# A change to a kernel

A Trainium2 kernel in raw Bass. Each change is traced through the code before it is run; then its result is given, and at the end why.

## The inputs

From the reference program:

~~~python
kernel_name = 'mk_macaron_d1_jaxref_r8_bceeae'
_drawn_inputs = setup_inputs
def setup_inputs(seed: int=0):
    np.random.seed(seed)
    _w = jnp.asarray
    def _L0_attn_setup():
        import jax, jax.numpy as jnp
        import numpy as np
        B, S, E, H = (2, 256, 128, 16)
        D = E // H
        key = jax.random.key(seed)
        ks = jax.random.split(key, 5)
        return {'hidden_states': jax.random.normal(ks[0], (B, S, E), dtype=jnp.float32), 'c_attn_w': jax.random.normal(ks[1], (E, 3 * E), dtype=jnp.float32) * 0.02, 'c_attn_b': jax.random.normal(ks[2], (3 * E,), dtype=jnp.float32) * 0.02, 'c_proj_w': jax.random.normal(ks[3], (E, E), dtype=jnp.float32) * 0.02, 'c_proj_b': jax.random.normal(ks[4], (E,), dtype=jnp.float32) * 0.02}
    _L0_attn_in = _L0_attn_setup()
    def _L0_ffn_setup():
        import jax, jax.numpy as jnp
        import numpy as np
        H, I, E_ROUTED, TOP_K = (128, 352, 7, 2)
        B, S = (4, 256)
        def _expert(h, g, u, d):
            return jnp.einsum('...i,hi->...h', jax.nn.silu(h @ g.T) * (h @ u.T), d)
        key = jax.random.key(seed)
        ks = jax.random.split(key, 10)
        sc = 0.02
        return {'x': jax.random.normal(ks[0], (B, S, H), dtype=jnp.float32), 'sg': jax.random.normal(ks[1], (I, H), dtype=jnp.float32) * sc, 'su': jax.random.normal(ks[2], (I, H), dtype=jnp.float32) * sc, 'sd': jax.random.normal(ks[3], (H, I), dtype=jnp.float32) * sc, 'rg': jax.random.normal(ks[4], (E_ROUTED, I, H), dtype=jnp.float32) * sc, 'ru': jax.random.normal(ks[5], (E_ROUTED, I, H), dtype=jnp.float32) * sc, 'rd': jax.random.normal(ks[6], (E_ROUTED, H, I), dtype=jnp.float32) * sc, 'wr': jax.random.normal(ks[7], (E_ROUTED, H), dtype=jnp.float32) * sc, 'rb': jnp.zeros((E_ROUTED,), dtype=jnp.float32)}
    _L0_ffn_in = _L0_ffn_setup()
    _d = {'L0_attn_hidden_states': _L0_attn_in['hidden_states'], 'L0_attn_c_attn_w': _L0_attn_in['c_attn_w'], 'L0_attn_c_attn_b': _L0_attn_in['c_attn_b'], 'L0_attn_c_proj_w': _L0_attn_in['c_proj_w'], 'L0_attn_c_proj_b': _L0_attn_in['c_proj_b'], 'L0_ffn_sg': _L0_ffn_in['sg'], 'L0_ffn_su': _L0_ffn_in['su'], 'L0_ffn_sd': _L0_ffn_in['sd'], 'L0_ffn_rg': _L0_ffn_in['rg'], 'L0_ffn_ru': _L0_ffn_in['ru'], 'L0_ffn_rd': _L0_ffn_in['rd'], 'L0_ffn_wr': _L0_ffn_in['wr'], 'L0_ffn_rb': _L0_ffn_in['rb']}
    _x0 = _d['L0_attn_hidden_states']
    _d['L0_attn_hidden_states'] = jax.random.normal(jax.random.fold_in(jax.random.key(seed), 1), (2, 1024, 128), dtype=_x0.dtype)
    del _x0
    return _d
def setup_inputs(seed=0):
    import zlib
    import numpy as np
    out = dict(_drawn_inputs(seed))
    spreads = {'L0_ffn_rb': (0.0, 0.8)}
    factors = {'L0_attn_c_attn_w': 8.0,
     'L0_attn_c_attn_b': 8.0,
     'L0_attn_c_proj_w': 8.0,
     'L0_attn_c_proj_b': 2.77,
     'L0_ffn_sg': 5.527,
     'L0_ffn_su': 5.253,
     'L0_ffn_sd': 5.278,
     'L0_ffn_rg': 8.0,
     'L0_ffn_ru': 8.0,
     'L0_ffn_rd': 8.0,
     'L0_ffn_wr': 8.0}
    for name, (base, spread) in spreads.items():
        noise = np.random.default_rng([zlib.crc32(name.encode()), seed]).standard_normal(out[name].shape)
        drawn = base * np.exp(spread * noise) if base else spread * noise
        out[name] = jnp.asarray(drawn.astype(out[name].dtype))
    for name, factor in factors.items():
        out[name] = (out[name] * factor).astype(out[name].dtype)
    return out
~~~

## The kernel

This version passes the check below. Parts that the changes do not touch are left out, as marked.

~~~python
from contextlib import ExitStack
import numpy as np
import concourse.bass as bass
from concourse import mybir
F32 = mybir.dt.float32
F32R = mybir.dt.float32r
BF16 = mybir.dt.bfloat16
ALU = mybir.AluOpType
ACT = mybir.ActivationFunctionType
AX = mybir.AxisListType
P = 128
BATCH, SEQ, EMB = 2, 1024, 128
HEADS, HDIM = 16, 8
TOKENS = BATCH * SEQ
TT = TOKENS // P
CHUNK = 512
NCH = TOKENS // CHUNK
TPC = CHUNK // P
HID, ROUTED = 352, 7
# ... lines 20 to 23 left out
GROUPS = BATCH * HEADS // 4
GPB = GROUPS // BATCH
KT = SEQ // P
NGATE = 8
def at(start, n):
    return slice(start, start + n) if isinstance(start, int) else bass.ds(start, n)
HT = [(0, P), (P, P), (2 * P, HID - 2 * P)]
GH, GL, UH, UL, DN = 0, HID, 2 * HID, 3 * HID, 4 * HID
WCOLS = 4 * HID + 3 * EMB
ACOLS = 3 * P
NJ = (2 * TOKENS + ROUTED * (P - 1)) // P
SPAN = 2 * TT
SPARES = TOKENS + NJ * P
HALF = TT // 2
PARTS = [(0, HALF), (HALF, TT)]
# ... lines 39 to 42 left out
REGION = TOKENS + P
# ... lines 44 to 50 left out
JOBS = [[("s", t) for t in range(b)] + [("r", j) for j in range(NJ)] + [("s", t) for t in range(b, TT)]
# ... lines 52 to 60 left out
def at_bank(f, q):
    return AT_BANKS[q % 2 if ONE_AT[f] <= q < ONE_AT_AGAIN[f] else 0]
# ... lines 63 to 72 left out
ROW = EMB + 2
ID, CODE = EMB, EMB + 1
# ... lines 75 to 88 left out
PRODUCTS = [(kt, 0) for kt in range(TPC)] + [(kt, 1) for kt in range(KT)]
NPV = len(PRODUCTS)
# ... lines 91 to 104 left out
def probs_places():
    places, end = [], 0
# ... lines 107 to 112 left out
PROBS_AT = probs_places()
# ... lines 114 to 133 left out
                [("max", 1, n) for n in range(1, LEAD)]
LOOPED = GROUPS - 2
# ... lines 136 to 142 stand in the diff
def count(p, u, each, more):
    return p * (3 * each) + (u * each + more)
def loads(p, u, d):
    return p + ((u + d) // 3 + 1)
G_BANK, U_BANK, Y_BANK, Z_BANK, R_BANK = (0, 2), (1, 3), 4, 6, 7
# ... lines 148 to 152 left out
          [(w, slice(x0, x1)) for w in ("g", "u") for x0, x1 in ((1, 4), (4, EXPERTS))]
SHARED_WEIGHTS = 2
# ... lines 155 to 162 stand in the diff
N_CONST2 = 6
N_SPARES = 4
# ... lines 165 to 170 left out
def place_memory(K, ctx):
    def sem(name):
        return ctx.enter_context(K.nc.semaphore(name))
    def sb(name, shape, dt=F32, scope=ctx):
        return scope.enter_context(K.nc.sbuf_tensor(name, shape, dt))
    K.z_dram = [K.nc.dram_tensor(f"z_rows{f}", (SORTED, ROW), F32, kind="Internal").ap() for f in range(2)]
    K.y_dram = [K.nc.dram_tensor(f"y_rows{f}", (SPARES + 2 * TOKENS, EMB), F32, kind="Internal").ap() for f in range(2)]
    K.q_dram = K.nc.dram_tensor("q_stack", (GROUPS * 4, 32, SEQ), F32, kind="Internal").ap()
    K.k_dram = K.nc.dram_tensor("k_stack", (GROUPS * 4, 32, SEQ), F32, kind="Internal").ap()
    K.out_tiles = K.result.rearrange("b (t p) e -> p (b t) e", p=P)
    K.x = sb("x", [P, TT, EMB])
    with ExitStack() as s:
        K.wall = sb("wall", [P, EXPERTS * WCOLS], F32R, scope=s)
    K.wall_f = sb("wall_f", [P, EXPERTS * WCOLS])
    K.small = {}
# ... lines 186 to 188 left out
    K.rw = sb("rw", [P, 2 * NGATE], F32R)
    K.ident = sb("ident", [P, P])
    K.ident_b = sb("ident_b", [P, P], BF16)
    K.mask_b = sb("mask_b", [P, P], BF16)
    K.b_q = sb("b_q", [P, 1])
    K.b_k = sb("b_k", [P, 1])
    K.b_qk = sb("b_qk", [P, 1])
    K.b_v = sb("b_v", [P, EMB])
    K.b_p = sb("b_p", [P, EMB])
    K.rb_row = sb("rb_row", [P, NGATE])
    K.rank = sb("rank", [P, NGATE])
    K.rank_i = sb("rank_i", [P, NGATE], mybir.dt.int32)
    K.lane_i = sb("lane_i", [P, 1], mybir.dt.int32)
    K.lane = sb("lane", [P, 1])
    K.stats = sb("stats", [P, NCH, TPC, 6])
    K.mv = sb("mv", [P, NCH, TPC, 2])
    K.var_e = sb("var_e", [P, NCH, TPC])
    K.half_neg = sb("half_neg", [P, TPC])
    K.rstd = sb("rstd", [P, NCH, TPC])
    K.m_neg = sb("m_neg", [P, NCH, TPC])
    K.mr_neg = sb("mr_neg", [P, NCH, TPC])
    K.z0 = sb("z0", [P, TPC, EMB])
    K.before_b = sb("before_b", [P, P], BF16)
    K.ones_b = sb("ones_b", [P, P], BF16)
    K.tile0 = sb("tile0", [P, NJ])
    K.ids = sb("ids", [P, TT])
    K.again = sb("again", [P, NGATE, TT])
    K.zero = sb("zero", [P, ROW])
    K.w = sb("w", [P, 2, TT])
    K.region = sb("region", [P, NGATE])
    K.spare = sb("spare", [P, NJ])
    K.rows_at = sb("rows_at", [P, NJ], mybir.dt.int32)
    K.d_run = sb("d_run", [P, NGATE * TT])
    K.d_cnt = sb("d_cnt", [P, N_CNT, NGATE])
    K.d_used = sb("d_used", [P, 1 + NGATE])
    K.pad_at = sb("pad_at", [P, ROUTED], mybir.dt.int32)
    K.to_row = sb("to_row", [P, NJ], mybir.dt.int32)
    K.slots = sb("slots", [P, SPAN], mybir.dt.int32)
    K.e_row = sb("e_row", [P, NJ])
    K.id_row = sb("id_row", [P, NJ])
    K.w_at = sb("w_at", [P, NJ], mybir.dt.int32)
    with ExitStack() as s:
        zt = [sb(f"zt_{part}", [P, TOKENS], F32R, scope=s) for part in ("h", "l")]
        with ExitStack() as s2:
            K.silu = sb("silu", [P, 2, HID], scope=s2)
            K.act = sb("act", [P, 2, ACOLS], scope=s2)
            K.at = sb("at", [P, 2, ACOLS], scope=s2)
            sb("gap3", [P, 2, ACOLS], scope=s2)
            with ExitStack() as s3:
                yc1 = sb("yc1", [P, 2, 2, TPC, EMB], scope=s3)
            K.zs_h = sb("zs_h", [P, 2, CHUNK], F32R, scope=s2)
            K.zs_l = sb("zs_l", [P, 2, CHUNK], F32R, scope=s2)
            K.ys = sb("ys", [P, RING_Y, EMB], scope=s2)
            K.idle = sb("idle", [P, PAUSE], BF16, scope=s2)
            K.col_i = sb("col_i", [P, 2 * NJ + TT], mybir.dt.int32, scope=s2)
            K.region_i = sb("region_i", [P, NGATE], mybir.dt.int32, scope=s2)
            sb("gap0", [P, 28], scope=s2)
            K.zg_late = sb("zg_late", [P, NJ - FIRST, ROW], scope=s2)
            z1 = sb("z1", [P, TPC, EMB], scope=s2)
            K.zg_early = sb("zg_early", [P, FIRST, ROW], scope=s2)
            K.zrow = [sb("zrow", [P, TT, ROW], scope=s2), None]
            sb("gap1", [P, 20], scope=s2)
            with ExitStack() as s3:
                K.nat = {w: sb(f"nat_{w}", [P, EXPERTS, HID], scope=s3) for w in ("g", "u")}
                K.nat_attn = sb("nat_attn", [P, 3 * EMB], scope=s3)
                K.nat_proj = sb("nat_proj", [P, EMB], scope=s3)
                K.nat_route = sb("nat_route", [P, NGATE], scope=s3)
                rows = sb("rows", [32, 2, CHUNK], scope=s3)
                K.rows0, K.rows1 = rows[:, 0, :], rows[:, 1, :]
            with ExitStack() as s3:
# ... lines 259 to 268 left out
                with ExitStack() as s4:
# ... lines 270 to 273 left out
                    K.ao_f = sb("ao_f", [P, 2, CHUNK], scope=s4)
# ... lines 275 to 281 left out
                    K.r_sel = sb("r_sel", [P, 2 * TT * NGATE], BF16, scope=s4)
                    K.d_pos = sb("d_pos", [P, NGATE * TT], scope=s4)
                    K.d_slot = sb("d_slot", [P, TT], scope=s4)
                    K.d_end = K.ao_f[:, 1, 0:LISTS[1][1] * SEGS]
                    K.d_raw = sb("d_raw", [P, 4, LISTS[1][1]], scope=s4)
                    K.d_start = sb("d_start", [P, SEGS + 1], scope=s4)
                    K.d_stop = sb("d_stop", [P, SEGS], scope=s4)
                    K.d_seg = sb("d_seg", [P, 3, SEGS], scope=s4)
    with ExitStack() as s:
        K.zrow[1] = sb("zrow_late", [P, TT, ROW], scope=s)
    zrows = [[rows[:, c * TPC:(c + 1) * TPC, 0:EMB] for c in range(NCH)] for rows in K.zrow]
    K.z = [zrows[0], [K.z0[:, :, :], z1[:, :, :]] * 2, zrows[1]]
    with ExitStack() as s:
        sb("below_yc0", [P, 15616], scope=s)
        yc0 = sb("yc0", [P, 2, 2, TPC, EMB], scope=s)
    K.yc = [(yc0, yc1)[c // 2][:, c % 2] for c in range(NCH)]
    with ExitStack() as s:
        K.o_all = sb("o_all", [P, GROUPS + 1, KT, 32], scope=s)
        K.probs = sb("probs", [P, 4 * PROBS], scope=s)
        K.vg = sb("vg", [P, KT, 4, 32], scope=s)
        K.queries = [None, None, sb("queries2", [P, SEQ], F32R, scope=s)]
        K.ot = sb("ot", [P, 2, CHUNK], scope=s)
        K.queries[0] = sb("queries0", [P, SEQ], F32R, scope=s)
        K.v_all = sb("v_all", [P, GROUPS, KT, 32], scope=s)
        K.queries[1] = sb("queries1", [P, SEQ], F32R, scope=s)
        K.rsum = sb("rsum", [P, 16, 1], scope=s)
        K.mxp = sb("mxp", [P, 4, KT, PER_HEAD], scope=s)
        K.nmax = sb("nmax", [P, 4, KT], scope=s)
        K.mm_hl = sb("mm_hl", [P, 2, 4, KT], F32R, scope=s)
        K.m_rows = sb("m_rows", [64, P], F32R, scope=s)
    K.psum = ctx.enter_context(K.nc.psum_tensor("psum", [P, 8, CHUNK], F32))
    K.ld = {n: sem(f"ld_{n}") for n in ("shared", "g", "u", "d", "small", "bias", "const", "out")}
    K.ld_x = [sem(f"ld_x{b}") for b in range(BATCH)]
    K.passed = sem("passed")
    K.consts = sem("consts")
    K.w_hi, K.w_lo = sem("w_hi"), sem("w_lo")
    K.sw_hi, K.sw_lo = sem("sw_hi"), sem("sw_lo")
    K.padded, K.blank, K.cleared, K.padded0 = sem("padded"), sem("blank"), sem("cleared"), sem("act_padded")
    K.wiped, K.ranked = sem("wiped"), sem("ranked")
    K.NS = [{n: sem(f"n{k}_{n}") for n in
                  ("bn", "mv", "rstd", "z", "tr", "hi", "lo")} for k in range(3)]
    K.RS = {n: sem(f"r_{n}") for n in ROUTE_STEPS}
    K.FF = [{n: sem(f"f{k}_{n}") for n in
                 ("up", "silu", "act", "tr", "at", "down", "yev", "ids", "zt", "zhi", "zlo", "mix", "weighted")} for k in range(2)]
    K.z_sc = [sem(f"z_sc{h}") for h in range(2)]
    K.spares, K.given = sem("spares"), sem("given")
    K.numbered, K.rows_known = sem("numbered"), sem("rows_known")
    K.blank_rows = [sem(f"blank_rows{f}") for f in range(2)]
    K.z_ld = [sem(f"z_ld{b}") for b in range(len(BATCHES))]
    K.y_st = [sem(f"y_st{v}") for v in range(RING_Y)]
    K.y_ld = [sem(f"y_ld{c}") for c in range(NCH)]
    K.consts2 = sem("consts2")
    K.rested, K.rests = sem("rested"), 0
    K.A = {n: sem(f"a_{n}") for n in
            ("qk", "q", "qf", "qh", "ql", "v", "vev", "vb",
             "ring", "taken", "mm", "sp", "ex", "mk", "pv", "oev", "vg", "ready", "nm", "rs", "og", "otr", "oh", "ol", "op", "bp", "xup")}
    K.q_st = [sem(f"q_st{c}") for c in range(NCH)]
    K.q_first = sem("q_first")
    K.k_st = [sem(f"k_st{c}") for c in range(NCH)]
    K.ld_k = [sem(f"ld_k{u}") for u in range(3)]
    K.ld_r = [sem(f"ld_r{u}") for u in range(3)]
def rows_of(K, js):
    if js.start < FIRST:
        return K.zg_early[:, js, :]
    return K.zg_late[:, js.start - FIRST:js.stop - FIRST, :]
def bank(K, n):
    return K.psum[:, n, :]
# ... lines 349 to 352 left out
def norm_stats_dve(K, k, c):
# ... lines 354 to 356 left out
    if c > 1 and k > 0:
        e.wait_ge(K.NS[k]["z"], c - 1)
    for t in range(TPC):
        e.bn_stats(K.stats[:, v, t, :], K.x[:, c * TPC + t, :]).then_inc(K.NS[k]["bn"], 1)
    e.wait_ge(K.NS[k]["bn"], TPC * (c + 1))
    for t in range(TPC):
        ins = e.bn_aggr(K.mv[:, v, t, :], K.stats[:, v, t, :])
    ins.then_inc(K.NS[k]["mv"], 1)
def norm_rstd_pool(K, k, c):
    e, v = K.nc.gpsimd, norm_place(k, c)
    e.wait_ge(K.NS[k]["mv"], c + 1)
    done = K.NS[k]["rstd"]
    e.tensor_scalar(K.var_e[:, v, :], K.mv[:, v, :, 1], LN_EPS, None, ALU.add).then_inc(done, 1)
    if z_on_act(k, c):
        e.tensor_scalar(K.m_neg[:, v, :], K.mv[:, v, :, 0], -1.0, None, ALU.mult).then_inc(done, 1)
        e.wait_ge(done, 4 * c + 2)
        e.tensor_tensor(K.rstd[:, v, :], K.var_e[:, v, :], K.half_neg[:, :], ALU.pow).then_inc(done, 1)
        e.wait_ge(done, 4 * c + 3)
        e.tensor_tensor(K.mr_neg[:, v, :], K.m_neg[:, v, :], K.rstd[:, v, :], ALU.mult).then_inc(done, 1)
    else:
# ... lines 377 to 383 stand in the diff
    if k == 0 and c == 2:
        e.wait_ge(K.NS[k]["z"], 2)
    if c > 1 and k == 1:
        e.wait_ge(K.NS[k]["tr"], c - 1)
    for t in range(TPC):
        ins = e.activation(K.z[k][c][:, t, :], K.x[:, c * TPC + t, :], ACT.Identity, bias=K.mr_neg[:, v, t:t + 1],
                           scale=K.rstd[:, v, t:t + 1])
    ins.then_inc(K.NS[k]["z"], 1)
def norm_z_dve(K, k, c):
# ... lines 393 to 399 stand in the diff
                              K.rstd[:, v, t:t + 1], ALU.subtract, ALU.mult)
    ins.then_inc(K.NS[k]["z"], 1)
def norm_tr_pe(K, k, c):
    e = K.nc.tensor
    if k == 1 and c == 0:
        e.wait_ge(K.FF[0]["at"], ONE_AT_AGAIN[0])
    elif k == 1:
# ... lines 407 to 414 stand in the diff
    elif c > 1:
        e.wait_ge(K.NS[k]["lo"], c - 1)
    for t in range(TPC):
        ins = e.transpose(bank(K, n_bank(k, c))[:, t * P:(t + 1) * P], K.z[k][c][:, t, :], K.ident[:, :])
    ins.then_inc(K.NS[k]["tr"], 1)
def norm_hi_act(K, k, c):
    K.nc.scalar.wait_ge(K.NS[k]["tr"], c + 1)
    K.nc.scalar.copy(K.zt_h[k][:, c * CHUNK:(c + 1) * CHUNK], bank(K, n_bank(k, c))).then_inc(K.NS[k]["hi"], 1)
def norm_lo_dve(K, k, c):
    cols = slice(c * CHUNK, (c + 1) * CHUNK)
    K.nc.vector.wait_ge(K.NS[k]["hi"], c + 1)
    K.nc.vector.tensor_tensor(K.zt_l[k][:, cols], bank(K, n_bank(k, c)), K.zt_h[k][:, cols].bitcast(F32), ALU.subtract)\
     .then_inc(K.NS[k]["lo"], 1)
def part_of(f, c):
    return next(h for h, (t0, t1) in enumerate(PARTS) if t0 <= c * TPC < t1)
def logits_pe(K, f, k, c):
# ... lines 431 to 433 left out
    e.wait_ge(K.NS[k]["lo"], c + 1)
    if f == 1 and c == 0:
        e.wait_ge(K.A["taken"], RING_LAST + 1)
    if f == 0 and c == 2:
        e.wait_ge(K.RS["slot"], routed(0, 0, "slot", 1))
# ... lines 439 to 442 left out
        ins = e.matmul(dst[:, 0:NGATE], zl, K.rw[:, 0:NGATE], start=False, stop=True, skip_group_check=True)
    ins.then_inc(K.RS["log"], 1)
ROUTE_STEPS = {"log": NCH, "biased": 1, "step": 12, "apart": 1, "tanh": 1, "w": 2, "pos": 1, "cnt": 13, "slot": 5, "at": 8}
def routed(f, h, name, n):
    return (2 * f + h) * ROUTE_STEPS[name] + n
def logits_done(f, h):
    return f * NCH + PARTS[h][1] // TPC
def chosen(K, f, h):
    t0, t1 = PARTS[h]
    flat = K.r_sel[:, 2 * t0 * NGATE:2 * t1 * NGATE]
    return flat.rearrange("p (r t e) -> p r t e", r=2, e=NGATE)
def router_logits_dve(K, f, h):
    e, s, (t0, t1) = K.nc.vector, K.RS, PARTS[h]
# ... lines 456 to 459 left out
    logits = bank(K, R_BANKS[f][h])[:, t0 * 2 * NGATE:t1 * 2 * NGATE].rearrange("p (t e) -> p t e", e=2 * NGATE)
    e.tensor_tensor(r_log, logits[:, :, 0:NGATE], K.rb_row[:, :].unsqueeze(1).to_broadcast([P, n, NGATE]),
                    ALU.add).then_inc(s["biased"], 1)
    e.wait_ge(s["biased"], routed(f, h, "biased", 1))
    e.tensor_tensor(r_log, r_log, logits[:, :, NGATE:], ALU.add).then_inc(s["step"], 1)
def router_dve(K, f, h, part):
    e, s, (t0, t1) = K.nc.vector, K.RS, PARTS[h]
    n, ts = t1 - t0, slice(t0, t1)
    code = K.zrow[f][:, ts, CODE]
    r_log, r_c, r_w = (v[:, ts, :] for v in (K.r_log, K.r_c, K.r_w))
    r_m, r_p2, sel = K.r_m[:, ts], K.r_p2[:, ts], chosen(K, f, h)
    def wide_of(v):
        return v.unsqueeze(2).to_broadcast([P, n, NGATE])
# ... lines 473 to 476 left out
        e.tensor_reduce(r_m, r_log, AX.X, ALU.max).then_inc(s["step"], 1)
        return
    e.wait_ge(s["step"], routed(f, h, "step", 2))
    e.tensor_tensor(r_c, r_log, wide_of(r_m), ALU.is_equal).then_inc(s["step"], 1)
    e.wait_ge(s["step"], routed(f, h, "step", 3))
    e.tensor_tensor(r_c, r_c, rank, ALU.mult).then_inc(s["step"], 1)
    e.wait_ge(s["step"], routed(f, h, "step", 4))
    e.tensor_reduce(code, r_c, AX.X, ALU.max).then_inc(s["step"], 1)
    e.wait_ge(s["step"], routed(f, h, "step", 5))
    e.tensor_tensor(sel[:, 0], r_c, wide_of(code), ALU.is_equal).then_inc(s["step"], 1)
    e.wait_ge(s["step"], routed(f, h, "step", 6))
    e.scalar_tensor_tensor(r_w, sel[:, 0], MASKED, r_log, ALU.mult, ALU.add).then_inc(s["step"], 1)
    e.wait_ge(s["step"], routed(f, h, "step", 7))
    e.tensor_reduce(r_p2, r_w, AX.X, ALU.max).then_inc(s["step"], 1)
    e.wait_ge(s["step"], routed(f, h, "step", 8))
    e.tensor_tensor(r_c, r_w, wide_of(r_p2), ALU.is_equal).then_inc(s["step"], 1)
    e.tensor_tensor(K.r_d[:, ts], r_m, r_p2, ALU.subtract).then_inc(s["apart"], 1)
    e.wait_ge(s["step"], routed(f, h, "step", 9))
    e.tensor_tensor(r_c, r_c, rank, ALU.mult).then_inc(s["step"], 1)
    e.wait_ge(s["apart"], routed(f, h, "apart", 1))
    e.wait_ge(s["step"], routed(f, h, "step", 10))
    e.tensor_reduce(r_m, r_c, AX.X, ALU.max).then_inc(s["step"], 1)
    e.wait_ge(s["step"], routed(f, h, "step", 11))
    e.tensor_tensor(sel[:, 1], r_c, wide_of(r_m), ALU.is_equal).then_inc(s["step"], 1)
def weights_tanh_act(K, f):
    K.nc.scalar.wait_ge(K.RS["apart"], routed(f, 1, "apart", 1))
    K.nc.scalar.activation(K.r_t[:, :], K.r_d[:, :], ACT.Tanh, scale=0.5).then_inc(K.RS["tanh"], 1)
# ... lines 504 to 521 left out
FIRST_HALF, FIRST_AT, ROUNDED, ROUNDED_UP, TILED, ENDS, TAKEN, JUMPS, TOTAL, PADS = range(N_CNT)
# ... lines 523 to 601 left out
def lists_dve(K, f, h, part):
    e, s = K.nc.vector, K.RS
    segments, ends_of, jumps_of = ((ROUTED, cnt(K, ENDS, ROUTED), cnt(K, JUMPS, ROUTED)),
# ... lines 605 to 646 left out
def weight(wall, base, col, n):
    if isinstance(base, int):
        return wall[:, base + col:base + col + n]
    return wall[:, WCOLS + col:ROUTED * WCOLS + col + n][:, bass.ds(base, n)]
def up_pe(K, f, q, base):
    e, s = K.nc.tensor, K.FF[f]
    kind, n = JOBS[f][q]
# ... lines 654 to 665 left out
    if f == 1 and q == 0:
        e.wait_ge(K.RS["slot"], routed(f, 0, "slot", 1))
    if f == 1 and q == 1:
        e.wait_ge(K.A["taken"], RING_END)
# ... lines 670 to 674 left out
    ins.then_inc(s["up"], 1)
def act_tr_pe(K, f, q):
# ... lines 677 to 682 left out
    if q >= 2:
        e.wait_ge(s["at"], q - 1 if ONE_AT[f] < q < ONE_AT_AGAIN[f] else q)
    elif q:
        e.wait_ge(s["at"], q)
    if q == ONE_AT[f]:
        e.wait_ge(K.RS["slot"], routed(f, 1, "slot", 1))
# ... lines 689 to 691 left out
def down_pe(K, f, q, base):
# ... lines 693 to 695 left out
    elif f == 0 and q == BEFORE[f]:
        e.wait_ge(K.ld["d"], 16)
    e.wait_ge(s["at"], q + 1)
    e.wait_ge(s["yev"], q)
    for k in range(3):
        ins = e.matmul(bank(K, Y_BANK)[:, 0:EMB], K.at[:, q % 2, k * P:(k + 1) * P], weight(K.wall_f, base, DN + k * EMB, EMB),
                       start=(k == 0), stop=(k == 2), skip_group_check=True)
    ins.then_inc(s["down"], 1)
def rows_loaded(f, b):
    return 16 * (f + 1) * BATCHES[b][1]
def rows_tr_pe(K, f, b):
# ... lines 707 to 716 left out
def load_place(K, f, j):
    if j in (0, WHOLE):
        K.nc.tensor.wait_ge(K.RS["at"], routed(f, 0 if j == 0 else 1, "at", 8))
# ... lines 720 to 748 left out
def silu_act(K, f, q):
    e, s = K.nc.scalar, K.FF[f]
    e.wait_ge(s["up"], q + 1)
    e.activation(silu_of(K, f, q), bank(K, G_BANK[up_bank(f, q)])[:, 0:HID], ACT.Silu).then_inc(s["silu"], 1)
def at_act(K, f, q):
    e, s = K.nc.scalar, K.FF[f]
    e.wait_ge(s["tr"], q + 1)
    if q >= 2:
        e.wait_ge(s["down"], q - 1)
    e.copy(K.at[:, q % 2, :], bank(K, at_bank(f, q))[:, 0:ACOLS]).then_inc(s["at"], 1)
def rows_hi_act(K, f, b):
    e, s = K.nc.scalar, K.FF[f]
    j0, n = BATCHES[b]
    e.wait_ge(s["zt"], b + 1)
    if b >= 2:
        e.wait_ge(s["up"], BEFORE[f] + BATCHES[b - 1][0])
    e.copy(K.zs_h[:, b % 2, 0:n * P], bank(K, Z_BANK)[:, 0:n * P]).then_inc(s["zhi"], 1)
# ... lines 766 to 780 left out
def act_dve(K, f, q):
    e, s = K.nc.vector, K.FF[f]
    e.wait_ge(s["silu"], q + 1)
    if q >= 2:
        e.wait_ge(s["tr"], q - 1)
    act, silu, up = K.act[:, q % 2, 0:HID], silu_of(K, f, q), bank(K, U_BANK[up_bank(f, q)])[:, 0:HID]
    e.tensor_tensor(act, silu, up, ALU.mult).then_inc(s["act"], 1)
# ... lines 788 to 806 left out
def yev_dve(K, f, q):
    e, s = K.nc.vector, K.FF[f]
    kind, n = JOBS[f][q]
# ... lines 810 to 863 left out
def ffn_dve(K, f):
    for step in range(NQ + 2):
# ... lines 866 to 878 left out
        for what, c in BEHIND_DVE[f].get(step, ()):
            late_dve(K, f, what, c)
PAUSE = 3 * P
def sort_pool(K, f, g):
    e, (r, t) = K.nc.gpsimd, divmod(g, TT)
    e.indirect_dma_start(K.z_dram[f], bass.IndirectOffsetOnAxis(ap=K.slots[:, g:g + 1], axis=0),
                         K.zrow[f][:, t, :], None).then_inc(K.z_sc[t // HALF], 16)
    if g % TT > 0:
        pause_pool(K, f == 1 and t < HALF)
def pause_pool(K, in_attention=False):
    rested_pool(K)
    where = K.queries[2][:, 0:PAUSE].bitcast(F32) if in_attention else K.idle[:, :]
# ... lines 891 to 900 left out
def sort_part_pool(K, f, h, first=0, last=SPAN):
    e, (t0, t1) = K.nc.gpsimd, PARTS[h]
    if first == 0:
        if f == 1:
            e.wait_ge(K.blank_rows[f], 16 * FILLS * LOOPED)
        e.wait_ge(K.numbered, 2 * f + h + 1)
        e.wait_ge(K.NS[2 * f]["z"], t1 // TPC)
        e.wait_ge(K.RS["slot"], routed(f, h, "slot", 5))
    for g in [r * TT + t for t in range(t0, t1) for r in range(2)][first:last]:
        sort_pool(K, f, g)
def scatters_pool(K, f):
    for j in range(NJ):
        if j == BATCHES[BATCH_OF[j]][0]:
            K.nc.gpsimd.wait_ge(K.FF[f]["ids"], 3 * BATCH_OF[j] + 3)
# ... lines 915 to 923 left out
def pads_sp(K):
    e = K.nc.sync
    e.wait_ge(K.RS["cnt"], routed(0, 1, "cnt", 4))
    _, rows = K.nc.values_load_multi_w_load_instructions(
# ... lines 928 to 931 left out
def rows_load_sp(K, f):
    e = K.nc.sync
    for b, (j0, n) in enumerate(BATCHES):
# ... lines 935 to 939 left out
        _, rows = K.nc.values_load_multi_w_load_instructions(
# ... lines 941 to 968 left out
def start_sp(K):
# ... lines 970 to 984 left out
    def rows(dram, a, b):
# ... lines 986 to 989 left out
def blank_extra_sp(K):
    rows = K.z_dram[0][ROUTED * REGION:, :].rearrange("(p a) c -> p a c", p=P)
# ... lines 992 to 1011 left out
def start_pool(K):
# ... lines 1013 to 1022 left out
    e.iota(K.rank_i[:, :], pattern=[[-1, NGATE]], base=NGATE, channel_multiplier=0).then_inc(K.blank, 1)
# ... lines 1024 to 1038 left out
    e.tensor_copy(K.ids[:, :], K.col_i[:, 2 * NJ:]).then_inc(K.given, 1)
# ... lines 1040 to 1049 left out
    e.memset(K.silu[:, :, :], 0.0).then_inc(K.consts2, 1)
    e.wait_ge(K.given, N_GIVEN)
    ids_pool(K, 0, 0)
    ids_pool(K, 0, 1)
    pad_pool(K, 0)
    e.sem_inc(K.consts2, 1)
def ids_pool(K, f, h):
    t0, t1 = PARTS[h]
    K.nc.gpsimd.tensor_copy(K.zrow[f][:, t0:t1, ID], K.ids[:, t0:t1]).then_inc(K.numbered, 1)
def pad_pool(K, f):
    if f == 1:
        K.nc.gpsimd.wait_ge(K.A["pv"], GROUPS * NPV)
    K.nc.gpsimd.memset(K.act[:, :, HID:], 0.0).then_inc(K.padded0, 1)
WIPES = 8
# ... lines 1064 to 1071 left out
def keys_clear(K, u):
    for p in range(0, P, GROUPS * 4):
        K.nc.sync.dma_start(K.keys[u][p:p + GROUPS * 4, :, :].bitcast(F32), K.q_dram[:, 0:4, :]).then_inc(K.cleared, 16)
def keys_cleared(n):
    return 16 * n * P // (GROUPS * 4)
def query_weights_pe(K):
# ... lines 1078 to 1080 left out
    e.wait_ge(K.NS[0]["lo"], 2)
# ... lines 1082 to 1085 left out
def weights_act(K):
# ... lines 1087 to 1089 left out
    for w, src in small_sources(K):
        e.copy(K.small[w + "h"][:, :], src).then_inc(K.sw_hi, 1)
    e.copy(K.rw[:, 0:NGATE], K.nat_route[:, :]).then_inc(K.sw_hi, 1)
# ... lines 1093 to 1098 left out
def weights_of(K, m):
    w, part = WEIGHTS[m]
    wall = K.wall[:, :].rearrange("p (x c) -> p x c", c=WCOLS)
    hi, lo = (GH, GL) if w == "g" else (UH, UL)
# ... lines 1103 to 1244 left out
def slot(K, u, d, n):
    return bank(K, SLOTS[((u + d) * NU + n) % 3])
def probs_of(K, n):
    at, size = 4 * PROBS_AT[n], 4 * width(*PRODUCTS[n])
# ... lines 1249 to 1319 left out
def ring_dve(K, what, d, n, p, u, r, r_bank, start=False):
    e = K.nc.vector
    e.wait_ge(K.A["ring"], r + 1)
    if what == "max":
# ... lines 1324 to 1327 left out
        e.tensor_reduce(K.mxp[:, heads[0]:heads[-1] + 1, i, which], scores, AX.X, ALU.max).then_inc(K.A["taken"], 1)
        if n == NMAX - 1:
            e.wait_ge(K.A["taken"], r + 1)
# ... lines 1331 to 1337 left out
    elif what == "mrow":
        if not start:
            e.wait_ge(K.ld_r[(u + d - 1) % 3], 32 * loads(p, u, d - 1))
        e.tensor_copy(K.m_rows[32 * n:32 * n + 32, :], bank(K, r_bank)[0:32, 0:P]).then_inc(K.A["taken"], 1)
    else:
        b = bank(K, r_bank).rearrange("p (m c) -> p m c", c=32)
        e.wait_ge(K.A["taken"], r)
# ... lines 1345 to 1347 left out
        e.tensor_tensor(dst, b[:, :, 0:HDIM], K.rsum[:, :, :].to_broadcast([P, 16, HDIM]), ALU.mult)\
         .then_inc(K.A["taken"], 1)
def dve_body(K, p, u, kind):
    for k, (what, d, n) in enumerate(RINGS[kind]):
        for step, c in EARLY_DVE.get((kind, k), ()):
# ... lines 1353 to 1358 stand in the diff
    e.memset(K.mxp[:, :, :, :], MASKED).then_inc(K.A["nm"], 1)
    for r, (what, d, n) in enumerate(RING_PROLOGUE):
        for step, c in SECOND_DVE.get(r, ()):
            late_dve(K, 0, step, c)
        ring_dve(K, what, d, n, 0, 0, r, RING[r % len(RING)], start=True)
# ... lines 1364 to 1369 left out
def unit_act(K, p, u, d, n):
# ... lines 1371 to 1375 left out
    if n == FIRST_UNIT[product] and freed > 0:
        e.wait_ge(K.A["pv"], freed)
# ... lines 1378 to 1380 left out
def oev_act(K, p, u, kind, half):
    e = K.nc.scalar
    e.wait_ge(K.A["pv"], count(p, u, NPV, HALF_DONE[half]))
# ... lines 1384 to 1388 left out
    e.copy(K.ot[:, half, :], bank(K, O_BANK)).then_inc(K.A["oev"], 1)
# ... lines 1390 to 1416 left out
def vg_pool(K, p, u):
    e = K.nc.gpsimd
    if p or u:
        e.wait_ge(K.A["pv"], count(p, u, NPV, 0))
# ... lines 1421 to 1427 stand in the diff
        if what == "m":
            mask_pool(K, p, u, masks)
            masks += 1
        elif what == "v":
            vg_pool(K, p, u)
        elif what == "n":
            norm_rstd_pool(K, 2, norms)
# ... lines 1435 to 1440 stand in the diff
def outputs_pool(K):
    e = K.nc.gpsimd
    e.wait_ge(K.FF[0]["yev"], NQ)
    e.wait_ge(K.NS[1]["tr"], NCH)
# ... lines 1445 to 1449 left out
def attn_pool(K):
    e = K.nc.gpsimd
    e.wait_ge(K.NS[1]["z"], NCH)
    e.wait_ge(K.A["vb"], NCH)
# ... lines 1454 to 1519 left out
def proj_tr_pe(K, c):
# ... lines 1521 to 1528 stand in the diff
    ins.then_inc(K.A["otr"], 1)
def proj_mm(K, c):
    e, u = K.nc.tensor, c % 2
    e.wait_ge(K.A["ol"], c + 1)
    for t in range(TPC):
        tc = slice(t * P, (t + 1) * P)
        ins = three(K, e, bank(K, PM_BANK[c])[:, tc], (K.ao_h[:, u, tc], K.ao_l[:, u, tc]), (K.small["ph"][:, :], K.small["pl"][:, :]))
    ins.then_inc(K.A["op"], 1)
def gather_act(K, c):
# ... lines 1538 to 1551 stand in the diff
    if c >= 2:
        e.wait_ge(K.A["op"], c - 1)
    e.copy(K.ao_h[:, u, :], bank(K, PT_BANK[c])).then_inc(K.A["oh"], 1)
def proj_lo_dve(K, c):
    e, u = K.nc.vector, c % 2
    e.wait_ge(K.A["oh"], c + 1)
    e.tensor_tensor(K.ao_l[:, u, :], bank(K, PT_BANK[c]), K.ao_h[:, u, :].bitcast(F32), ALU.subtract).then_inc(K.A["ol"], 1)
def proj_x_dve(K, c):
# ... lines 1560 to 1562 left out
    e.tensor_tensor(xc, xc, bank(K, PM_BANK[c]).rearrange("p (t e) -> p t e", e=EMB), ALU.add).then_inc(K.A["xup"], 1)
def proj_bias_pool(K, c):
    xc = K.x[:, c * TPC:(c + 1) * TPC, :]
# ... lines 1566 to 1601 stand in the diff
    elif step == "proj":
        proj_mm(K, c)
    elif step == "norm_tr":
        norm_tr_pe(K, 2, c)
    elif step == "logits":
# ... lines 1607 to 1655 left out
def late_dve(K, f, step, c):
    if step == "proj_lo":
        proj_lo_dve(K, c)
    elif step == "x":
        K.nc.vector.wait_ge(K.A["bp"], c + 1)
        proj_x_dve(K, c)
    elif step == "stats":
        K.nc.vector.wait_ge(K.A["xup"], c + 1)
        norm_stats_dve(K, 2, c)
    elif step == "z":
        norm_z_dve(K, 2, c)
    elif step == "lo0":
        norm_lo_dve(K, 0, c)
    elif step == "query":
        query_weights_dve(K)
    elif step == "small":
        weights_small_dve(K)
    elif step == "weights_lo":
        weights_lo_dve(K, c)
    elif step == "norm_lo":
        norm_lo_dve(K, 2, c)
    elif step == "router":
        router_dve(K, f, *c)
    elif step == "places":
        places_dve(K, f, c)
    elif step == "lists":
        lists_dve(K, f, *c)
    elif step == "segments":
        segments_dve(K, f, c)
    elif step == "weights":
        weights_dve(K, f)
    elif step == "mix":
        mix_dve(K, f, c)
        mix_rest_dve(K, f, c)
    elif step == "mix_first":
        mix_dve(K, f, c)
    elif step == "mix_rest":
        mix_rest_dve(K, f, c)
    elif step == "n_stats":
        norm_stats_dve(K, 1, c)
    elif step == "n_lo":
        norm_lo_dve(K, 1, c)
    else:
        q_dve(K, c)
def build(nc, tokens, attn_w, attn_b, proj_w, proj_b, gate_s, up_s, down_s, gate_r, up_r, down_r,
# ... lines 1701 to 1707 left out
    with ExitStack() as ctx:
# ... lines 1709 to 1766 left out
        def _(e):
# ... lines 1768 to 1773 left out
            e.wait_ge(K.NS[1]["z"], 2)
# ... lines 1775 to 1785 left out
            v_bias_pool(K, 2)
            v_bias_pool(K, 3)
# ... lines 1788 to 1798 stand in the diff
        def _(e):
            for c in range(NCH):
# ... lines 1801 to 1816 left out
def laid_out(name, a):
# ... lines 1818 to 1823 left out
    elif name in ("ffn_sd", "ffn_rd"):
        rows = np.moveaxis(a.reshape(-1, EMB, HID), -1, 0)
# ... lines 1826 to 1842 left out
~~~

## The check

Each version is built for the chip and then run in the instruction-level simulator with its race detector on. The run must end, and the outputs must be finite and agree with the reference within bounds. A version can fail by a data race, a semaphore race, a deadlock, NaN or inf, wrong values, a read of memory that it has not written, or a refusal by the build. The simulator fills memory that was never written with NaN and refuses most reads of bytes that still belong to an earlier tile. The race detector takes semaphore waits and drains, with what follows from them, as order. Queue order serves between TensorE's matmuls and transposes, except in the row-tile case below; on another engine it does not order a compute instruction's write after an earlier compute instruction's read, whatever the distance. It also counts as data races, when nothing orders them, two engines on one PSUM bank and 32-partition quadrant, reads included; two matmuls from different row tiles of one tiling mode into one bank and quadrant; and two Pool instructions in which different Q7 cores both read or both write the same 16 partitions, the cores being counted from each operand's start partition. A wait on an engine's compute instruction covers its earlier compute instructions. Most reads of SBUF or PSUM bytes last written under another tensor's name are refused, padding included.

## Change 1, to the kernel above

~~~diff
--- before.py
+++ after.py
@@ -136,7 +136,7 @@
 LOOP3 = LOOPED // 3
 LOOP, LAST_BUT_ONE, LAST = 0, 1, 2
 RINGS = [ring_of_body(True, True), ring_of_body(True, False), ring_of_body(False, False)]
-ORDERS = ['RURUURURURRaaaaRURURRRUURRaURURURURUURRURURURaaURRURURURURUURURUURaaaaaRURURURURRURURURURUUR', 'RURURURUURRaaaaRRURRUURURRaURURURURUURRURRUURUaURRURUaUUERUURUEUaaaaaUUUEUUURUEUUU', 'RUUaUUEUUaaaUEUEUUaUUEUUUaUUUUEUaUUUaUUURUUaaEaaW']
+ORDERS = ['RURUURURURRaaaaRURURRRUURRaURURURURUURRURURURaaURRURURURURUURURUURaaaaaRURURURURRURURURURUUR', 'RURURURUURRaaaaRRURRUURURRaURURURURUURRURRUURUaURRURUaUUERUURUEUaaaaaUUUEUUURUEUUU', 'RUUaUUEUUaaaUEUEUUaUUREUUUaUUEUUEUaUEUUaUUUUUaaEaaW']
 RINGN = len(RINGS[LOOP])
 RING0 = [len(RING_PROLOGUE), len(RING_PROLOGUE), len(RING_PROLOGUE) + len(RINGS[LAST_BUT_ONE]) - RINGN]
 RING_END = RING0[LAST] + RINGN * (GROUPS - 1) + len(RINGS[LAST])
@@ -155,8 +155,8 @@
 ROUTED_WEIGHTS = list(range(SHARED_WEIGHTS, len(WEIGHTS)))
 RING_LAST = RING0[LAST] + RINGN * (GROUPS - 1)
 EARLY_BANKS = [RING[(RING_LAST + k) % len(RING)] for k in range(3)]
-PT_BANK = [EARLY_BANKS[0], EARLY_BANKS[1], 6, 7]
-PM_BANK = [EARLY_BANKS[0], EARLY_BANKS[1], 6, 7]
+PT_BANK = [EARLY_BANKS[0], EARLY_BANKS[1], EARLY_BANKS[2], 6]
+PM_BANK = PT_BANK
 LATE_N_BANK = [EARLY_BANKS[2], EARLY_BANKS[1], 7, 6]
 R_BANKS = [[R_BANK, R_BANK], [EARLY_BANKS[0], R_BANK]]
 N_CONST = 6
@@ -377,7 +377,7 @@
         e.wait_ge(done, 4 * c + 1)
         e.tensor_tensor(K.rstd[:, v, :], K.var_e[:, v, :], K.half_neg[:, :], ALU.pow).then_inc(done, 3)
 def z_on_act(k, c):
-    return c != 1 if k == 0 else k == 1 or c == 2
+    return c != 1 if k == 0 else k == 1 or c == 3
 def norm_z_act(K, k, c):
     e, v = K.nc.scalar, norm_place(k, c)
     e.wait_ge(K.NS[k]["rstd"], 4 * c + 4)
@@ -393,7 +393,7 @@
     e, v = K.nc.vector, norm_place(k, c)
     e.wait_ge(K.NS[k]["rstd"], 4 * c + 4)
     e.wait_ge(K.NS[k]["mv"], c + 1)
-    if c == 3 or k == 0:
+    if k == 0:
         e.wait_ge(K.NS[k]["z"], c)
     for t in range(TPC):
         ins = e.tensor_scalar(K.z[k][c][:, t, :], K.x[:, c * TPC + t, :], K.mv[:, v, t, 0:1],
@@ -407,8 +407,10 @@
         e.wait_ge(*((K.FF[0]["zlo"], len(BATCHES)) if c == 1 else (K.FF[0]["act"], NQ)))
     elif k == 2 and c == 0:
         e.wait_ge(K.A["taken"], RING_LAST)
+    elif k == 2 and c == 2:
+        e.wait_ge(K.RS["slot"], routed(1, 0, "slot", 1))
     elif k == 2:
-        e.wait_ge(K.A["xup"], (2, 4, 4)[c - 1])
+        e.wait_ge(K.A["xup"], c + 1)
     e.wait_ge(K.NS[k]["z"], c + 1)
     if k == 0 and c == 3:
         e.wait_ge(K.NS[k]["lo"], c)
@@ -1353,6 +1355,8 @@
             late_dve(K, 1, step, c)
         number = count(p, u, RINGN, RING0[kind] + k)
         ring_dve(K, what, d, n, p, u, number, RING[number % len(RING)])
+    for step, c in EARLY_DVE.get((kind, len(RINGS[kind])), ()):
+        late_dve(K, 1, step, c)
 def attn_dve(K):
     e = K.nc.vector
     e.memset(K.mm_hl[:, :, :, :].bitcast(F32), 0.0).then_inc(K.A["mm"], 1)
@@ -1421,7 +1425,7 @@
     src = K.v_all[:, at(count(p, u, 1, 0), 1), :, :].rearrange("p g t (j c) -> p (g t j) c", c=HDIM)
     dst = K.vg[:, :, :, :].rearrange("p t j c -> p (t j) c")[:, :, 0:HDIM]
     e.tensor_copy(dst, src).then_inc(K.A["vg"], 1)
-LAST_POOL = "vmnmimnmmssmmm"
+LAST_POOL = "vmnmimnmgmsmmmn"
 def pool_body(K, p, u, kind):
     masks, norms, sorted_at = 0, 0, 0
     for what in LAST_POOL if kind == LAST else "v" + KT * "m":
@@ -1435,6 +1439,8 @@
             norms += 1
         elif what == "i":
             ids_pool(K, 1, 0)
+        elif what == "g":
+            gather_pool(K)
         else:
             sort_part_pool(K, 1, 0, sorted_at, sorted_at + 1)
             sorted_at += 1
@@ -1521,8 +1527,8 @@
     e, u = K.nc.tensor, c % 2
     if c < 2:
         e.wait_ge(K.A["taken"], RING_LAST + c + 1 - len(RING))
-    else:
-        e.wait_ge(K.A["ol"], c - 1)
+    elif c == 2:
+        e.wait_ge(K.NS[2]["lo"], 1)
     e.wait_ge(K.A["og"], c + 1)
     for t in range(TPC):
         ins = e.transpose(bank(K, PT_BANK[c])[:, t * P:(t + 1) * P], K.ao_f[:, u, t * P:(t + 1) * P], K.ident[:, :])
@@ -1538,14 +1544,19 @@
     e, b, u = K.nc.scalar, c // 2, c % 2
     if c == 0:
         e.wait_ge(K.A["taken"], RING0[LAST_BUT_ONE] + RINGN * (GROUPS - 2))
-    if c == 2:
-        e.wait_ge(K.A["taken"], RING_END)
-    elif c == 3:
+    if c == 3:
         e.wait_ge(K.A["taken"], RING_END + 1)
-    if c >= 2:
-        e.wait_ge(K.A["otr"], c - 1)
+        e.wait_ge(K.A["og"], 3)
+        e.wait_ge(K.A["otr"], 2)
     src = K.o_all[:, 1 + b * GPB:1 + (b + 1) * GPB, TPC * (c % 2):TPC * (c % 2) + TPC, :]
     e.copy(K.ao_f[:, u, :].rearrange("p (t g m) -> p g t m", g=GPB, m=32), src).then_inc(K.A["og"], 1)
+def gather_pool(K):
+    e = K.nc.gpsimd
+    e.wait_ge(K.A["taken"], RING_END)
+    e.wait_ge(K.A["og"], 2)
+    e.wait_ge(K.A["otr"], 1)
+    e.tensor_copy(K.ao_f[:, 0, :].rearrange("p (t g m) -> p g t m", g=GPB, m=32), K.o_all[:, 1 + GPB:1 + 2 * GPB, 0:TPC, :])\
+     .then_inc(K.A["og"], 1)
 def proj_act(K, c):
     e, u = K.nc.scalar, c % 2
     e.wait_ge(K.A["otr"], c + 1)
@@ -1566,36 +1577,36 @@
     K.nc.gpsimd.tensor_tensor(xc, xc, K.b_p[:, :].unsqueeze(1).to_broadcast([P, TPC, EMB]), ALU.add)\
      .then_inc(K.A["bp"], 1)
 EARLY_PE = [(), (("proj_tr", 0), ("proj_tr", 1), ("proj", 0), ("proj", 1)),
-            (("norm_tr", 0), ("norm_tr", 1), ("logits", 0), ("logits", 1), ("places", 0), ("up", 0))]
+            (("norm_tr", 0), ("norm_tr", 1), ("logits", 0), ("logits", 1), ("proj_tr", 2), ("places", 0), ("proj", 2), ("up", 0))]
 OEV_BEHIND = ((0, 14), (0, 37))
 EARLY_ACT = {(LAST_BUT_ONE, 0, 13): (("gather", 0),), (LAST_BUT_ONE, 0, 18): (("gather", 1),),
              (LAST_BUT_ONE, 0, 34): (("proj", 0),), (LAST_BUT_ONE, 0, 37): (("proj", 1),),
-             (LAST, 0, 13): (("norm_hi", 0),), (LAST, 0, 17): (("norm_hi", 1),), (LAST, 0, 37): (("silu", 0),)}
+             (LAST, 0, 13): (("norm_hi", 0),), (LAST, 0, 17): (("norm_hi", 1),), (LAST, 0, 25): (("proj", 2),), (LAST, 0, 37): (("silu", 0),)}
 EARLY_DVE = {(LAST_BUT_ONE, len(RINGS[LAST_BUT_ONE]) - 1): (("proj_lo", 0), ("proj_lo", 1)),
              (LAST, 0): (("x", 0), ("stats", 0), ("x", 1), ("stats", 1), ("z", 0), ("z", 1)),
-             (LAST, 1): (("norm_lo", 0), ("norm_lo", 1), ("router", (0, 0)), ("router", (0, 1)), ("places", 0),
-                         ("segments", 0), ("lists", (0, 0)), ("lists", (0, 1)), ("lists", (0, 2)), ("lists", (0, 3)))}
+             (LAST, 1): (("norm_lo", 0), ("norm_lo", 1)),
+             (LAST, 2): (("router", (0, 0)), ("router", (0, 1)), ("proj_lo", 2), ("places", 0), ("segments", 0), ("x", 2),
+                         ("stats", 2), ("lists", (0, 0)), ("lists", (0, 1)), ("lists", (0, 2)), ("lists", (0, 3)), ("z", 2))}
 FRONT_PE = {10: (("places", 1),), 47: (("n_tr", 0),), 48: (("q", 0),), 50: (("n_tr", 1),), 51: (("q", 1),)}
 BETWEEN_ACT = [{0: (("query", 0), ("hi0", 2)), 1: (("hi0", 3),), 48: (("q", 0),), 51: (("q", 1),)}, {}]
 BEHIND_ACT = [{**{2 * k + 2: (("weights", m),) for k, m in enumerate(ROUTED_WEIGHTS)},
                20: (("tanh", 0),), 42: (("weigh", 0),), 44: (("weigh", 1),), 45: (("n_z", 0),), 46: (("n_hi", 0),),
                47: (("n_z", 1),), 49: (("n_hi", 1),)},
-              {2: (("z", 2),), 3: (("norm_hi", 2), ("norm_hi", 3)), 20: (("tanh", 0),), 39: (("weigh", 0),), 41: (("weigh", 1),), 52: (("results", 1),)}]
+              {2: (("z", 3),), 3: (("norm_hi", 3),), 20: (("tanh", 0),), 39: (("weigh", 0),), 41: (("weigh", 1),), 52: (("results", 1),)}]
 FRONT_DVE = {0: (("router", (0, 0)), ("router", (0, 1))), 1: (("places", 0),), 4: (("segments", 0),),
              5: (("lists", (0, 0)), ("lists", (0, 1))), 6: (("lists", (0, 2)), ("lists", (0, 3))),
              7: (("router", (1, 0)),), 8: (("router", (1, 1)),), 10: (("places", 1),), 14: (("segments", 1),),
              15: (("lists", (1, 0)),), 16: (("lists", (1, 1)),), 17: (("lists", (1, 2)),), 18: (("lists", (1, 3)),)}
 BEHIND_DVE = [{0: (("query", 0),), **{2 * k + 3: (("weights_lo", m),) for k, m in enumerate(ROUTED_WEIGHTS)}, 19: (("small", 0),), 22: (("weights", 0),), 42: (("mix", 0),), 43: (("n_stats", 0),), 44: (("mix", 1),), 45: (("n_stats", 1),),
                46: (("n_lo", 0),), 48: (("q_lo", 0),), 49: (("n_lo", 1),), 51: (("q_lo", 1),)},
-              {0: (("proj_lo", 2), ("proj_lo", 3)), 1: (("x", 2), ("stats", 2), ("x", 3), ("stats", 3)), 2: (("z", 3),),
-               3: (("norm_lo", 2), ("norm_lo", 3)), 4: (("router", (1, 1)),), 8: (("segments", 1),), 9: (("lists", (1, 0)),),
+              {0: (("norm_lo", 2), ("proj_lo", 3)), 1: (("x", 3), ("stats", 3)), 3: (("norm_lo", 3),), 4: (("router", (1, 1)),), 8: (("segments", 1),), 9: (("lists", (1, 0)),),
                10: (("lists", (1, 1)),), 11: (("lists", (1, 2)),), 12: (("lists", (1, 3)),), 22: (("weights", 0),),
                39: (("mix_first", 0),), 40: (("mix_rest", 0),), 41: (("mix_first", 1),), 42: (("mix_rest", 1),), 54: (("mix", 2),)}]
 FRONT_POOL = {25: 0, 27: 1}
-TAIL_PE = {2: (("proj", 2), ("proj", 3)), 4: (("norm_tr", 2), ("norm_tr", 3))}
-BETWEEN_PE = [{0: (("query", 0), ("tr0", 2), ("places", 0)), 1: (("tr0", 3),), 3: (("logits0", 2),), 4: (("logits0", 3),)}, {1: (("proj_tr", 2), ("proj_tr", 3)), 4: (("logits", 2), ("logits", 3)), 6: (("places", 1),)}]
+TAIL_PE = {0: (("norm_tr", 2),), 2: (("proj", 3),), 4: (("norm_tr", 3),)}
+BETWEEN_PE = [{0: (("query", 0), ("tr0", 2), ("places", 0)), 1: (("tr0", 3),), 3: (("logits0", 2),), 4: (("logits0", 3),)}, {1: (("proj_tr", 3),), 2: (("logits", 2),), 4: (("logits", 3),), 6: (("places", 1),)}]
 BETWEEN_DVE = [{0: (("lo0", 2),), 1: (("lo0", 3),)}, {4: (("router", (1, 0)),), 6: (("places", 1),)}]
-TAIL_ACT = {0: (("gather", 2), ("gather", 3), ("proj", 2), ("proj", 3))}
+TAIL_ACT = {0: (("gather", 3), ("norm_hi", 2), ("proj", 3))}
 def late_pe(K, f, step, c):
     if step == "proj_tr":
         proj_tr_pe(K, c)
@@ -1788,11 +1799,10 @@
             attn_pool(K)
             sort_part_pool(K, 1, 0, LAST_POOL.count("s"), 4)
             pad_pool(K, 1)
-            sort_part_pool(K, 1, 0, 4, 8)
-            norm_rstd_pool(K, 2, 2)
+            sort_part_pool(K, 1, 0, 4, 7)
             norm_rstd_pool(K, 2, 3)
             ids_pool(K, 1, 1)
-            sort_part_pool(K, 1, 0, 8)
+            sort_part_pool(K, 1, 0, 7)
             sort_part_pool(K, 1, 1)
             scatters_pool(K, 1)
         @block.vector
~~~

### Trace

1. The diff, in order.
- `ORDERS[2]`: the second `R` moves forward; two more `E`.
- `PT_BANK`/`PM_BANK`: tile 2 to `EARLY_BANKS[2]`, tile 3 to bank 6.
- `z_on_act`: for k=2, z 2 goes to DVE and z 3 to ACT.
- `norm_z_dve`: the `z` wait for c == 3 goes.
- `norm_tr_pe`: c=2 waits on `slot`, the others on `xup` c+1.
- `dve_body`: work keyed past the last ring also runs.
- `LAST_POOL`: gains `g` and a last `n`; loses one `s`.
- `pool_body`: branch `g`.
- `proj_tr_pe`: c=2 waits on `lo` 1; c=3 has only `og`.
- `gather_act`/`gather_pool`: gather 2 moves to Pool; gather 3 waits on `og` 3, `otr` 2, `taken` RING_END+1.
- Schedule tables: tile 2's projection, x, stats and z move into the last attention body.
- Pool tail: `sort_part_pool` split 4, 7, rest; `norm_rstd_pool(K, 2, 2)` removed there.

2. Counts in `ORDERS[2]`. The old string has 28 `U`, 12 `a`, 2 `R`, 6 `E`. The new one has 28 `U`, 12 `a`, 2 `R`, 8 `E`. `EARLY_PE[2]` now has 8 entries. `NPV` = 4 + 8 = 12 equals the `a` count. The masks in `LAST_POOL` are still 8 and its `n` count is 3 (c = 0, 1, 2), so rstd 2 replaces the removed tail call. It has one `s`; the tail then runs from `count("s")` = 1 to 4, 4 to 7 and 7 onwards, so every sort is issued once.

3. Does `EARLY_DVE[(LAST, 2)]` run? Two `R` in the order give `len(RINGS[LAST])` = 2, so k takes 0 and 1, and the added loop looks up key 2. It runs after ring 1, hence after `taken` reaches RING_END. The output of the very last half follows as RING_END+1, which gather 3 already waited for.

4. Semaphore order. On `og`, gathers 0 and 1 are ACT's, Pool waits for 2 and makes 3, and ACT waits for 3 and makes 4. On `z`, DVE makes 1, 2 and 3. ACT's z 3 waits for `rstd` 16, which needs `mv` 4, raised by DVE's stats 3 in `BEHIND_DVE` step 1, later on DVE than z 2. The increments cannot swap.

5. Can the last body deadlock? DVE after ring 1: router 0, `proj_lo` 2 (needs `oh` 3), places, x 2, stats 2, lists, z 2. ACT makes `oh` 3 behind unit 25 and needs `otr` 3. PE issues `proj_tr` 2 at its fifth `E`, after 17 `U`; with the 10 units already ahead (38 - 28), unit 25 is issued by then. `proj_tr` 2 needs `og` 3 from Pool's `g`, which needs RING_END, reached before DVE asks for `oh` 3. Pool's `s` needs `slot` 5 from places; x 2 behind it on DVE needs `op` 3, made at the seventh `E`, with 7 `a` before it. Those cover products (0..3, 0) and (0..2, 1), whose diagonal masks are the first four, ahead of `g`. No cycle appears in the printed lines.

6. PSUM. `proj_tr` 2 enters `EARLY_BANKS[2]` after `lo` 1, the last read of norm tile 0 there. Could `up` 0 or 1 overtake x 2's read of that bank? The eighth `E` follows the tenth `a`, product (5, 1), whose mask stands after `s`; `s` waits for `slot` 5, raised on DVE by places, ahead of x 2. Even if PV waits for its mask as its role requires, that leads back only to places, not to x 2; what holds `up` 1 behind x 2 is likely `norm_tr` 2 in `TAIL_PE`, which waits for `z` 3, made on DVE after x 2; the PE lines that place it are left out.

7. Ring 1 uses `EARLY_BANKS[1]`, which also holds norm tile 1. Formerly `logits` 1, waiting for `lo` 2, stood ahead of that `R` on PE; now it stands behind. Whether the ring's PE code has its own wait is left out, so this is only a possible race with `norm_lo` 1.

8. SBUF: which bytes does the moved z 2 write? `K.z` at k=2 is `zrows[1]`, slices of `K.zrow[1]`, named `zrow_late`, [P, TT, ROW] with TT=16 and ROW=130, so 520 bytes a row. It is opened in its own `ExitStack`, closed, and followed by the stack for `yc0`, closed, and then the stack whose first tensor is `o_all`. Nothing stays allocated between them, so `zrow_late` and `o_all` start at the same byte. The kernel overlays deliberately in this way, as with `wall` and `wall_f`.

9. Offsets from that base. z of tile c covers rows 4c to 4c+3: bytes 2080c to 2080(c+1), less two columns a row. c=0, 1 end at 4160. c=2 spans 4160 to 6240. `o_all` is [P, GROUPS + 1, KT, 32] fp32 with GROUPS=8, KT=8: 1024 bytes per group index. Batch 0 is at indices 1..4, bytes 1024 to 5119; batch 1 at 5..8, bytes 5120 to 9215. z 0 and z 1 therefore touch only index 0 and batch 0, which gathers 0 and 1 have consumed.

10. z 2 overwrites most of index 5 (5120 to 6143) and the head of index 6. Index 5, kt 0..3 is 5120 to 5631, read by `gather_pool`. z 2 waits for `rstd` 12, made by the last `n` in `LAST_POOL`, behind `g`, so that read is over. Index 5, kt 4..7 is 5632 to 6143. Row 10's z lies at 5200 to 5711 and row 11's at 5720 to 6231, so nearly all of it is replaced.

11. Who reads bytes 5632 to 6143, and when? `gather` 3 takes `o_all[:, 5:9, 4:8, :]`. It stands in `TAIL_ACT[0]` and waits for `taken` RING_END+1, the DVE output of the last half. That output comes after `dve_body`, whose closing loop ends with `("z", 2)`. So z 2 is before the read on every schedule. Formerly z 2 was ACT's, in `BEHIND_ACT` step 2, after gather 3 on that engine. Nothing rewrites index 5 in between: the last output belongs to the last group, index 8.

12. The order is fixed by semaphores, so this is no race between z 2 and gather 3. ACT reads, under the name `o_all`, bytes last written under `zrow_late`; that read is refused. Without the refusal, normalized rows would enter the projection of tile 3 as wrong values.

13. Weighing: step 7's race depends on an unseen line. The overlay in steps 8 to 11 follows from printed shapes and is certain whenever gather 3 runs. The forecast is a refused read of bytes that hold another tensor's data.

Verdict before the run: it reads memory that it has not written, or goes out of bounds (chance of passing: 7 in 100).

### Result

The version read memory that it had not written, or went out of bounds.

~~~text
RuntimeError: Attempt to read data for sbuf tensor o_all (id: 110) accessed memory that's potentially conflicting with
  - zrow_late (line 175, 
~~~

## Why change 1 failed

Another version passed the same check. Against the failing version (the hunks that bear on the fault; 6 others are left out):

~~~diff
--- before.py
+++ after.py
@@ -246,7 +246,7 @@
             K.zg_late = sb("zg_late", [P, NJ - FIRST, ROW], scope=s2)
             z1 = sb("z1", [P, TPC, EMB], scope=s2)
             K.zg_early = sb("zg_early", [P, FIRST, ROW], scope=s2)
-            K.zrow = [sb("zrow", [P, TT, ROW], scope=s2), None]
+            K.zrow = [sb("zrow", [P, TT, ROW], scope=s2), None, None]
             sb("gap1", [P, 20], scope=s2)
             with ExitStack() as s3:
                 K.nat = {w: sb(f"nat_{w}", [P, EXPERTS, HID], scope=s3) for w in ("g", "u")}
@@ -288,8 +288,13 @@
                     K.d_stop = sb("d_stop", [P, SEGS], scope=s4)
                     K.d_seg = sb("d_seg", [P, 3, SEGS], scope=s4)
     with ExitStack() as s:
-        K.zrow[1] = sb("zrow_late", [P, TT, ROW], scope=s)
-    zrows = [[rows[:, c * TPC:(c + 1) * TPC, 0:EMB] for c in range(NCH)] for rows in K.zrow]
+        K.zrow[1] = sb("zrow_late", [P, HALF, ROW], scope=s)
+        sb("below_at", [P, 1536], scope=s)
+        at_late = sb("at_late", [P, 2, ACOLS], scope=s)
+        sb("below_zrow", [P, 2224], scope=s)
+        K.zrow[2] = sb("zrow_last", [P, HALF, ROW], scope=s)
+    K.at = [at_early, at_late]
+    zrows = [[zrow_of(K, f, c * TPC, (c + 1) * TPC)[:, :, 0:EMB] for c in range(NCH)] for f in range(2)]
     K.z = [zrows[0], [K.z0[:, :, :], z1[:, :, :]] * 2, zrows[1]]
     with ExitStack() as s:
         sb("below_yc0", [P, 15616], scope=s)
@@ -340,6 +345,10 @@
     K.k_st = [sem(f"k_st{c}") for c in range(NCH)]
     K.ld_k = [sem(f"ld_k{u}") for u in range(3)]
     K.ld_r = [sem(f"ld_r{u}") for u in range(3)]
+def zrow_of(K, f, t0, t1):
+    if f == 1 and t0 >= HALF:
+        return K.zrow[2][:, t0 - HALF:t1 - HALF, :]
+    return K.zrow[f][:, t0:t1, :]
 def rows_of(K, js):
     if js.start < FIRST:
         return K.zg_early[:, js, :]
@@ -395,6 +404,8 @@
     e.wait_ge(K.NS[k]["mv"], c + 1)
     if k == 0:
         e.wait_ge(K.NS[k]["z"], c)
+    if k == 2 and c == 2:
+        e.wait_ge(K.A["pv"], GROUPS * NPV - 4)
     for t in range(TPC):
         ins = e.tensor_scalar(K.z[k][c][:, t, :], K.x[:, c * TPC + t, :], K.mv[:, v, t, 0:1],
                               K.rstd[:, v, t:t + 1], ALU.subtract, ALU.mult)
~~~

`("z", 2)` now runs in the closing loop of `dve_body`, before the DVE output that raises `taken` to RING_END + 1. `gather_act` waits for that value before c = 3 reads `o_all`. `zrow_late` and `o_all` open at one byte. Rows are 520 bytes, so z 2 writes between 4160 and 6231. Batch 1 begins at 5120, and gather 3 reads index 5, kt 4 to 7, bytes 5632 to 6143. z 2 has already replaced nearly all of them. The message names `o_all` and `zrow_late` but no instruction; in the printed code gather 3 is the only read of these `o_all` bytes after z 2.

In the passing kernel z 2 stood in `BEHIND_ACT`, after gather 3 on ACT.

The repair keeps only HALF rows (4160 bytes) in `zrow_late`. `zrow_last` starts at 4160 + 6144 + 3072 + 8896 = 22272, past the 9216 bytes of `o_all`, and `zrow_of` sends z 2 there. The new `pv` wait at GROUPS * NPV - 4 = 92 holds z 2 back, likely for attention buffers now below it. This moves the bytes, so it is a cure.

The deciding rule, that most reads of bytes last written under another tensor's name are refused, is the checker's. By the code's semaphore order a chip would feed normalized rows into tile 3's projection (not run).

The trace in hindsight. The forecast was right. Steps 8 to 11 decided it, and their byte counts hold on recount.

Step 1 is false for `norm_tr_pe`: "the others on `xup` c+1". Only c = 1 and c = 3 do; c = 0 keeps `e.wait_ge(K.A["taken"], RING_LAST)`.

Steps 6 and 7 rested on left-out PE lines. The printed hunks of the repair change neither order, and the repaired version passed; six hunks are left out, so this suggests but does not prove that neither doubt was a race in the failing version. Step 5's "10 units already ahead" rested on a unit count that is not printed; the passing version shows no deadlock.

To carry over. When a write moves earlier in a kernel that overlays buffers by closing and reopening `ExitStack` scopes, compute its byte range from the common base and check that every reader of the older tensor's bytes in that range has finished.
